# A change to a kernel

A Trainium2 kernel in raw Bass. Each change is traced through the code before it is run; then its result is given, and at the end why.

## The inputs

From the reference program:

~~~python
kernel_name = 'mk_gps_d2_gnn_r16_a771d1'
~~~

The reference program's inputs, by name, type and shape:

~~~text
x: float32 [625, 1024]
src: int32 [20000]
dst: int32 [20000]
edge_type_8: int32 [20000]
L0_gnn_weight: float32 [8, 1024, 1024]
L0_gnn_root: float32 [1024, 1024]
L0_gnn_bias: float32 [1024]
L0_gnn_w_gate: float32 [2048, 1024]
L0_gnn_b_gate: float32 [1024]
L0_mix_Wq: float32 [1024, 1024]
L0_mix_bq: float32 [1024]
L0_mix_Wk: float32 [1024, 1024]
L0_mix_bk: float32 [1024]
L0_mix_Wv: float32 [1024, 1024]
L0_mix_bv: float32 [1024]
L0_mix_Wo: float32 [1024, 1024]
L0_mix_bo: float32 [1024]
L0_ffn_q_nw: float32 [255, 1024]
L0_ffn_q_nb: float32 [255]
L0_ffn_q_w1: float32 [256, 1024, 16]
L0_ffn_q_b1: float32 [256, 16]
L0_ffn_q_w2: float32 [256, 16, 1024]
L0_ffn_q_b2: float32 [256, 1024]
L0_ffn_k_nw: float32 [255, 1024]
L0_ffn_k_nb: float32 [255]
L0_ffn_k_w1: float32 [256, 1024, 16]
L0_ffn_k_b1: float32 [256, 16]
L0_ffn_k_w2: float32 [256, 16, 1024]
L0_ffn_k_b2: float32 [256, 1024]
L0_ffn_v_nw: float32 [255, 1024]
L0_ffn_v_nb: float32 [255]
L0_ffn_v_w1: float32 [256, 1024, 16]
L0_ffn_v_b1: float32 [256, 16]
L0_ffn_v_w2: float32 [256, 16, 1024]
L0_ffn_v_b2: float32 [256, 1024]
L0_ffn_f_nw: float32 [255, 1024]
L0_ffn_f_nb: float32 [255]
L0_ffn_f_w1: float32 [256, 1024, 16]
L0_ffn_f_b1: float32 [256, 16]
L0_ffn_f_w2: float32 [256, 16, 1024]
L0_ffn_f_b2: float32 [256, 1024]
L1_gnn_W: float32 [1024, 1024]
L1_gnn_b: float32 [1024]
L1_mix_Wq: float32 [1024, 1024]
L1_mix_bq: float32 [1024]
L1_mix_Wk: float32 [1024, 1024]
L1_mix_bk: float32 [1024]
L1_mix_Wv: float32 [1024, 1024]
L1_mix_bv: float32 [1024]
L1_mix_Wo: float32 [1024, 1024]
L1_mix_bo: float32 [1024]
L1_ffn_index_b: int32 [128]
L1_ffn_index_t: int32 [128]
L1_ffn_sw1: float32 [512, 1024]
L1_ffn_sb1: float32 [512]
L1_ffn_sw2: float32 [512, 1024]
L1_ffn_sb2: float32 [512]
L1_ffn_sw3: float32 [1024, 512]
L1_ffn_sb3: float32 [1024]
L1_ffn_s_ln_g: float32 [512]
L1_ffn_s_ln_b: float32 [512]
L1_ffn_sg_w: float32 [1, 1024]
L1_ffn_sg_b: float32 [1]
L1_ffn_eg_w: float32 [8, 1024]
L1_ffn_eg_b: float32 [8]
L1_ffn_exp_bias: float32 [8]
L1_ffn_ew1: float32 [8, 512, 1024]
L1_ffn_eb1: float32 [8, 512]
L1_ffn_ew2: float32 [8, 512, 1024]
L1_ffn_eb2: float32 [8, 512]
L1_ffn_ew3: float32 [8, 1024, 512]
L1_ffn_eb3: float32 [8, 1024]
L1_ffn_sel_ln_g: float32 [512]
L1_ffn_sel_ln_b: float32 [512]
~~~

## The kernel

This version passes the check below. Parts that the changes do not touch are left out, as marked.

~~~python
from contextlib import ExitStack
import numpy as np
import concourse.bass as bass
from concourse import mybir
F32 = mybir.dt.float32
BF16 = mybir.dt.bfloat16
F32R = mybir.dt.float32r
I32 = mybir.dt.int32
U32 = mybir.dt.uint32
U16 = mybir.dt.uint16
F16 = mybir.dt.float16
ALU = mybir.AluOpType
ACT = mybir.ActivationFunctionType
AX_X = mybir.AxisListType.X
N = 625
T = 125
NT = N // T
HC = 313
NC2 = 2 * HC
D = 1024
P = 128
KC = D // P
R = 8
# ... lines 24 to 28 left out
LEAVES = 256
LEAF_W = 16
DEPTH = 8
GROUP_LEAVES = P // LEAF_W
GROUPS = LEAVES // GROUP_LEAVES
STEPS = GROUPS + NT - 1
# ... lines 35 to 37 left out
HID = 512
HK = HID // P
RING = 8
# ... lines 41 to 45 left out
COLS = {}
_at = 0
# ... lines 48 to 54 stand in the diff
    _at += _n
NCOLS = _at
# ... lines 57 to 64 stand in the diff
BESIDE = [("q0", m) for m in range(4, 8)] + [("o0", m) for m in range(8)] + [("root", m) for m in range(8)]
def packs_beside(name, m):
    if (name, m) not in BESIDE:
        return range(0)
    at = BESIDE.index((name, m))
    return range(at * PACKS // len(BESIDE), (at + 1) * PACKS // len(BESIDE))
AT, SLOT, JOB = {}, [], {}
def _job(name, i, slot):
    AT[name, i] = len(SLOT)
    JOB.setdefault(name, len(SLOT))
    SLOT.append(slot)
_next = 0
# ... lines 77 to 87 stand in the diff
                     ("coef", 1), ("scat", 8)]):
    for _i in range(_n):
# ... lines 90 to 97 left out
        if (_name, _i) == ("gate_x", 1):
            _job("sums", 0, _next)
# ... lines 100 to 108 stand in the diff
class Count:
    def __init__(self, n=0):
# ... lines 111 to 113 left out
    def next(self, by=1):
        self.n += by
        return self.now()
    def now(self):
        return self.turn + self.n if not isinstance(self.turn, int) else self.n + self.turn
    def before(self, n):
# ... lines 120 to 128 left out
def gps_kernel(nc, x_tok, xT, wts, tree_w, tree_b2, tree_tab, edges, cols, mix_rows, head_rows, tree, ident_in, gate_cols, gate_rows, eb12, eb3,
# ... lines 130 to 132 left out
    with ctx:
# ... lines 134 to 139 left out
        def sem(name):
# ... lines 141 to 147 stand in the diff
        asum = sb("asum", [P, NT, NC2])
        tmp_a = sb("tmp_a", [P, 1024])
        tmp_b = sb("tmp_b", [P, 1024])
        mu = sb("mu", [P, NC2])
        rstd = sb("rstd", [P, NC2])
        ident = sb("ident", [P, P])
        ones = sb("ones", [P, P])
        col = sb("col", [P, NCOLS])
        tree_sb = sb("tree_sb", [P, 2, LEAVES], BF16)
# ... lines 157 to 159 left out
        iota_n = sb("iota_n", [P, NC2])
# ... lines 161 to 163 left out
        def tok(b):
            return big[0:T, b, :].rearrange("p (t d) -> p t d", t=NT)
        X, XN, B2, B3, B4, B5, B6 = (feat(i) for i in range(7))
# ... lines 167 to 207 left out
        def halves(ap):
            return ap.rearrange("p (h c) -> p h c", h=2)
        def pair(j, rows=P):
# ... lines 211 to 213 left out
        product_ready = sem("product_ready")
        psum_free = [sem(f"psum_free{i}") for i in range(PAIRS)]
        operands_ready = sem("operands_ready")
# ... lines 217 to 247 left out
        out_ready = sem("out_ready")
# ... lines 249 to 260 stand in the diff
        xn_back = sem("xn_back")
# ... lines 262 to 284 stand in the diff
        onehot = small[:, 18:26]
# ... lines 286 to 295 left out
        leaf_c = small[0:T, 88:93]
        key_c = small[0:T, 93:98]
        rank_c = small[0:T, 98:103]
        cnt = small[:, 103:105]
        upto = small[:, 105:107]
# ... lines 301 to 306 left out
        mix_rows_sb = [big[0:1, 4, 0:2048], big[0:1, 5, 0:2048]]
        bd = big[:, 6, 3040:3040 + KC * P].rearrange("p (h c) -> p h c", h=KC)
# ... lines 309 to 316 stand in the diff
        moe_x = big[:, 3, 3072:4096].rearrange("p (k m) -> p k m", k=KC)
        hot_tok = big[0:T, 3, 4096:4096 + NT * P].rearrange("p (t m) -> p t m", t=NT)
# ... lines 319 to 333 left out
        def await_taken(eng, n):
            for s in range(PAIRS):
                if uses(n, s):
                    eng.wait_ge(psum_free[s], uses(n, s))
        def await_one(eng, n):
            eng.wait_ge(psum_free[SLOT[n]], uses(n, SLOT[n]) + 1)
# ... lines 340 to 395 left out
        def _(pool):
# ... lines 397 to 418 left out
            pool.dma_start(X, xT).then_inc(x_in, 16)
            await_taken(pool, JOB["ln0_back4"] + 1)
            pool.dma_start(xn_dram, XN).then_inc(xn_spilled, 16)
            pool.wait_ge(xn_rows_spilled, 16)
            await_taken(pool, JOB["kv0"] + KC)
            pool.dma_start(tok(3), xn_rows_dram).then_inc(xn_rows_back, 16)
            await_taken(pool, AT["o0", KC - 1] + 1)
            pool.dma_start(res_dram, X).then_inc(res_spilled, 16)
# ... lines 427 to 431 left out
            def bias_rows(layer):
# ... lines 433 to 489 stand in the diff
            for dst, src in moe_loads:
                pool.dma_start(dst, src).then_inc(rows_in, 16)
        @block.tensor
        def _(pe):
# ... lines 494 to 496 left out
            def mm(o, lhsT, rhs, start, stop, inc=None):
                ins = pe.matmul(o, lhsT, rhs, start=start, stop=stop)
                if inc is not None:
                    ins.then_inc(inc, 1)
                elif held[0]:
                    ins.then_inc(pieces_used, held[0])
                    held[0] = 0
                return ins
            def begin(n=None):
                n = job.n if n is None else n
                if uses(n, SLOT[n]):
                    pe.wait_ge(psum_free[SLOT[n]], job.before(n))
                return ps[SLOT[n]]
            def taken_all():
                await_taken(pe, job.n)
# ... lines 512 to 516 left out
            def feature_major(lhs_rhs, between=()):
                acc = begin(job.n + len(between))
                last = len(lhs_rhs) - 1
                for k, (lhsT, rhs) in enumerate(lhs_rhs):
                    for h in range(2):
                        mm(acc[0:lhsT.free_size(), 512 * h:512 * h + HC], lhsT,
                           rhs[:, HC * h:HC * (h + 1)], k == 0, k == last,
                           product_ready if (k, h) == (last, 1) else None)
                    if k < len(between):
                        count_pack(between[k])
                job.next()
# ... lines 528 to 538 left out
            def weight_block(act, n_out=8, name=None):
                for m in range(n_out):
                    w = next_piece()
                    feature_major([(w[:, P * k:P * (k + 1)], act[:, k, :]) for k in range(KC)],
                                  packs_beside(name, m))
                    held[0] += 1
# ... lines 545 to 585 left out
            def turn_back(b, t):
                acc = begin()
                for k in range(KC):
                    at = 512 * (k // 4) + T * (k % 4)
                    ins = pe.transpose(acc[:, at:at + T], tok(b)[:, t, P * k:P * (k + 1)], ident[0:T, 0:T])
                ins.then_inc(product_ready, 1)
                job.next()
# ... lines 593 to 645 left out
            for r in range(R):
# ... lines 647 to 651 left out
                for m in range(KC):
# ... lines 653 to 657 left out
                    for k in range(KC):
                        for w, part in ((high, 0), (high, 1), (low, 0)):
                            for h in range(2):
                                at = NC2 * k + HC * h
# ... lines 662 to 667 left out
            pe.wait_ge(operands_ready, stage("u"))
# ... lines 669 to 689 stand in the diff
                mm(acc[:, 1:2], tri, cnt[:, 1:2], False, True)
                for lt in range(2):
# ... lines 692 to 708 stand in the diff
                    acc = begin()
# ... lines 710 to 716 left out
                def output(parity, behind):
                    n = job.n - behind
                    pe.wait_ge(psum_free[SLOT[n]], job.before(n) + 1)
# ... lines 720 to 726 left out
                pe.wait_ge(operands_ready, stage(f"plan_{f}"))
# ... lines 728 to 737 left out
                for step in range(LOOPED, STEPS):
                    if step + 1 < STEPS:
# ... lines 740 to 756 stand in the diff
            for t in range(NT):
                await_one(pe, JOB["scores"] + t)
                acc = begin()
                for k in range(NT):
                    at = T * k if k < 4 else 512
                    ins = pe.transpose(acc[0:T, at:at + T], probs[:, t, T * k:T * (k + 1)],
                                       ident[0:T, 0:T])
# ... lines 764 to 780 stand in the diff
            for t in range(NT):
                acc = begin()
                for s in range(NT):
                    at = T * s if s < 4 else 512
                    ins = pe.transpose(acc[0:T, at:at + T], asum[0:T, s, T * t:T * (t + 1)],
                                       ident[0:T, 0:T])
                ins.then_inc(product_ready, 1)
# ... lines 788 to 795 left out
            pe.wait_ge(operands_ready, stage("x_mixed1"))
# ... lines 797 to 881 left out
        def _(act):
# ... lines 883 to 939 left out
            def tree_steps(f):
                func = ACT.Gelu if f == "f" else ACT.Relu
                fi = "qkvf".index(f)
                job = Count(JOB[f"steps_{f}"])
                def hidden(step, parity):
                    g = act.value_load(plan[0:1, fi, 0, bass.ds(step, 1)], min_val=0, max_val=GROUPS - 1)
                    act.wait_ge(product_ready, job.now() + 1)
                    act.activation(hid[:, parity, :], ps[SLOT[job.n]][:, 0:T], func,
                                   bias=col[:, bass.ds(g + COLS[f"{f}_b1"], 1)]).then_inc(from_scalar, 1)
                act.wait_ge(operands_ready, stage(f"plan_{f}"))
                hidden(0, 0)
                job.n += 1
                with act.Fori(0, LOOPED // UNROLL) as i:
                    job.enter(i, 2 * UNROLL)
                    for u in range(UNROLL):
                        hidden(i * UNROLL + (u + 1), (u + 1) % 2)
                        job.n += 2
                job.leave(LOOPED // UNROLL - 1, 2 * UNROLL)
                for step in range(LOOPED + 1, STEPS):
                    hidden(step, step % 2)
                    job.n += 2
# ... lines 961 to 970 stand in the diff
                for t in range(NT + 2):
                    if t < NT:
                        root_of_var(t)
# ... lines 974 to 980 stand in the diff
                act.activation(halves(dst[:, m, :]), halves(out_ready_at(j)[:])[:, :, 0:HC], ACT.Identity,
                               bias=col[:, COLS[bias] + m:COLS[bias] + m + 1]).then_inc(psum_free[SLOT[j]], 1)
            for m in range(KC):
                take_block("gate_x", m, B3, "gate_b")
            await_taken(act, JOB["gate_x"] + KC + 1)
            act.dma_start(gate_dram, B3).then_inc(gate_spilled, 16)
# ... lines 987 to 1009 left out
            for r in range(R):
# ... lines 1011 to 1018 left out
                else:
                    act.wait_ge(counts_done, 1)
                    act.dma_start(B4, res_dram).then_inc(res_back, 16)
                    act.dma_start(B6, xn_dram).then_inc(xn_back, 16)
# ... lines 1023 to 1025 left out
            for k in range(KC):
                act.wait_ge(to_scalar, told.next())
# ... lines 1028 to 1038 stand in the diff
            act.activation(dis, dis, ACT.Sqrt).then_inc(from_scalar, 1)
            mix_tokens(1)
# ... lines 1041 to 1044 left out
            for c in range(HK):
                j = JOB["shared"] + 2 * c
                act.wait_ge(product_ready, j + 1)
                if c >= 2:
                    out_taken(j - 3)
                act.activation(halves((tmp_a, tmp_b)[c % 2][:, 0:NC2]), pair(j), ACT.Silu,
                               bias=col[:, COLS["sb1"] + c:COLS["sb1"] + c + 1]).then_inc(psum_free[SLOT[j]], 1)
# ... lines 1052 to 1070 left out
        def _(v):
            job = Count()
            heard = Count()
            def product(rows=P):
                v.wait_ge(product_ready, job.now() + 1)
                p = pair(job.n, rows)
                job.next()
                return p
            def wide(rows=P):
                v.wait_ge(product_ready, job.now() + 1)
                p = ps[SLOT[job.n]][0:rows, :]
                job.next()
                return p
            def freed():
                return psum_free[SLOT[job.n - 1]]
            def scalar_done():
                v.wait_ge(from_scalar, heard.next())
            def bias(name, k=0):
                return col[:, COLS[name] + k:COLS[name] + k + 1]
# ... lines 1090 to 1190 left out
            def mix_query(layer, m):
                p = product()
                scalar_done()
                at = KC * (2 * layer + 1) + m
                v.scalar_tensor_tensor(halves(B2[:, m, :]), p, shifted[:, at:at + 1],
                                       halves(buffer(m)[:, 0:NC2]), ALU.add, ALU.max).then_inc(freed(), 1)
            def mix_apply(layer):
# ... lines 1198 to 1200 left out
                v.reciprocal(mu[0:HEADS, :], mu[0:HEADS, :]).then_inc(operands_ready, 1)
                for hp in range(KC):
                    v.wait_ge(psum_free[SLOT[job.n]], uses(job.n, SLOT[job.n]) + 1)
# ... lines 1204 to 1234 stand in the diff
                turn = turns[:, 0:GROUPS]
# ... lines 1236 to 1242 stand in the diff
                for k in range(NT - 1):
                    v.scalar_tensor_tensor(spare[k % 2], ends, float(T * (k + 1)), so_far, ALU.is_ge,
# ... lines 1245 to 1254 left out
                v.tensor_tensor(tile, iota_n[0:1, 0:STEPS], group, ALU.subtract)
# ... lines 1256 to 1270 stand in the diff
                def hidden(g, tile, parity):
                    scalar_done()
                    v.scalar_tensor_tensor(hid[:, 2 + parity, :], leaf_sorted[f][:, bass.ds(tile * T, T)],
                                           col[:, bass.ds(g + COLS["row_leaf"], 1)], hid[:, parity, :],
# ... lines 1275 to 1284 stand in the diff
                    heard.enter(i, UNROLL)
                    tile = load(1, i * UNROLL)
                    for u in range(UNROLL):
                        step = i * UNROLL + (u + 1)
                        after = load(1, step)
                        hidden(load(0, step), after, (u + 1) % 2)
                        output(tile)
                        v.drain()
                        tile = after
                job.leave(LOOPED // UNROLL - 1, 2 * UNROLL)
                heard.leave(LOOPED // UNROLL - 1, UNROLL)
                for step in range(LOOPED, STEPS):
                    if step + 1 < STEPS:
# ... lines 1298 to 1312 stand in the diff
            v.tensor_copy(edge_f, edge_i)
# ... lines 1314 to 1479 left out
            for m in range(KC):
# ... lines 1481 to 1485 left out
                v.tensor_tensor(X[:, m, :], B5[:, m, :], B4[:, m, :], ALU.add)
# ... lines 1487 to 1513 stand in the diff
                v.tensor_copy(probs[:, t, HC:N], s[:, 1, 0:N - HC])
# ... lines 1515 to 1520 left out
                v.reciprocal(row_sum[:, t:t + 1], row_sum[:, t:t + 1])
# ... lines 1522 to 1527 stand in the diff
                              p[:, 0:4 * T].rearrange("p (k c) -> p k c", k=4))
                v.tensor_copy(probsT[:, 4, T * t:T * (t + 1)], p[:, 512:512 + T]).then_inc(freed(), 1)
            for m in range(KC):
                add_product(XN, m)
            v.drain()
# ... lines 1533 to 1550 stand in the diff
            norm("ln2", 2)
            v.tensor_reduce(dis, asum[0:T, :, 0:N], AX_X, ALU.add)
# ... lines 1553 to 1563 left out
            ins.then_inc(operands_ready, 1)
# ... lines 1565 to 1727 left out
            v.engine_nop().then_inc(out_ready, 1)
# ... lines 1729 to 1736 left out
def columns(vec):
    return vec.reshape(-1, P).T
def tree_pieces(w1, w2):
    first = by_output(w1.transpose(1, 0, 2).reshape(D, LEAVES * LEAF_W))
    return interleave(first, by_row(w2.reshape(LEAVES * LEAF_W, D)))
def tree_tables():
# ... lines 1743 to 1750 stand in the diff
    return out
def tree_matrix():
    m = np.zeros((LEAVES, LEAVES), np.float32)
    for leaf in range(LEAVES):
        node = 0
        for level in range(DEPTH):
            right = leaf >> (DEPTH - 1 - level) & 1
            m[node, leaf] = 1.0 if right else -1.0
            node = 2 * node + 1 + right
    return m
def kernel(**a):
# ... lines 1762 to 1792 left out
    tables = {k: columns(v) for k, v in parts.items()}
    for f in "qkvf":
        tables[f"{f}_nb"] = columns(padded(a[f"L0_ffn_{f}_nb"]))
# ... lines 1796 to 1801 stand in the diff
    n_edges = a["src"].shape[0]
# ... lines 1803 to 1827 left out
    first = 8 + 8 * R + 16 + 32 + 6
# ... lines 1829 to 1833 left out
~~~

## The check

Each version is built for the chip and then run in the instruction-level simulator with its race detector on. The run must end, and the outputs must be finite and agree with the reference within bounds. A version can fail by a data race, a semaphore race, a deadlock, NaN or inf, wrong values, a read of memory that it has not written, or a refusal by the build. The simulator fills memory that was never written with NaN and refuses most reads of bytes that still belong to an earlier tile.

## Change 1, to the kernel above

~~~diff
--- before.py
+++ after.py
@@ -48,7 +48,7 @@
 for _name, _n in [("gnn0_b", 8), ("gate_b", 8), ("mix0_bq", 8), ("mix0_bo", 8),
                   ("q_nb", 2), ("k_nb", 2), ("v_nb", 2), ("f_nb", 2),
                   ("q_b1", GROUPS), ("k_b1", GROUPS), ("v_b1", GROUPS), ("f_b1", GROUPS),
-                  ("row_leaf", GROUPS),
+                  ("row_leaf", GROUPS), ("rights", 2),
                   ("gnn1_b", 8), ("mix1_bq", 8), ("mix1_bo", 8),
                   ("sb1", 4), ("sb2", 4), ("sb3", 8), ("ln_g", 4), ("ln_b", 4)]:
     COLS[_name] = _at
@@ -57,8 +57,12 @@
 def norm_jobs(name):
     order = ["in0", "in1", "in2", "back0", "in3", "back1", "in4", "back2", "back3", "back4"]
     return [(f"{name}_{k}", 1) for k in order]
-def route_jobs(f):
-    return [(f"nodes_{f}", 2), (f"leaves_{f}", 2), (f"order_{f}", 4)]
+def nodes_job(f):
+    return [(f"nodes_{f}", 2)]
+def leaf_jobs(f):
+    return [(f"leaves_{f}", 2), (f"key_{f}", 1), (f"leafc_{f}", 1), (f"upto_{f}", 1)]
+def order_jobs(f):
+    return [(f"order_{f}", 1), (f"sorted_{f}", 1)]
 def mix_jobs(layer):
     return [(f"k{layer}", 5), (f"v{layer}", 5), (f"kv{layer}", 8), (f"q{layer}", 8), (f"norm{layer}", 1),
             (f"apply{layer}", 16), (f"o{layer}", 8)]
@@ -77,11 +81,13 @@
 for _name, _n in ([(f"ln0_back{_t}", 1) for _t in range(NT)] + [("gate_x", 8)] + mix_jobs(0) + [("root", 8)]
                   + [(f"{k}{r}", n) for r in range(R) for k, n in (("cnt", 1), ("agg", 8), ("rel", 8))]
                   + [("gate", 8)]
-                  + norm_jobs("ln1") + route_jobs("q") + route_jobs("k") + route_jobs("v")
-                  + [("sort_q", 8), ("steps_q", 2 * STEPS), ("sort_k", 8), ("steps_k", 2 * STEPS),
-                     ("turn_q", 8), ("sort_v", 8), ("steps_v", 2 * STEPS), ("turn_k", 8)]
-                  + [("scores", 5), ("probsT", 5), ("att", 8), ("tokB", 5)] + route_jobs("f")
-                  + [("sort_f", 8), ("steps_f", 2 * STEPS), ("turn_f", 8)]
+                  + norm_jobs("ln1") + nodes_job("q") + nodes_job("k") + leaf_jobs("q") + nodes_job("v") + order_jobs("q")
+                  + leaf_jobs("k") + leaf_jobs("v") + order_jobs("k") + order_jobs("v")
+                  + [("sort_q", NT), ("steps_q", 2 * STEPS), ("sort_k", NT), ("steps_k", 2 * STEPS),
+                     ("turn_q", NT), ("sort_v", NT), ("steps_v", 2 * STEPS), ("turn_k", NT)]
+                  + [("scores", 5), ("probsT", 5), ("att", 8), ("tokB", 5)]
+                  + nodes_job("f") + leaf_jobs("f") + order_jobs("f")
+                  + [("sort_f", NT), ("steps_f", 2 * STEPS), ("turn_f", NT)]
                   + norm_jobs("ln2") + [("adjT", 5), ("rowsum", 1), ("agg_l1", 8), ("gcn", 8)] + mix_jobs(1)
                   + norm_jobs("ln3") + [("shared", 8), ("lns", 2), ("so", 8), ("gather", 1),
                      ("moe_sel", 1), ("onehotT", 1), ("eb3", 1), ("exp", 4 * EXPERTS), ("hit", 1),
@@ -100,9 +106,9 @@
             _next = (_next + 1) % PAIRS
 def uses(n, slot):
     return SLOT[:n].count(slot)
-ROUTE_STAGES = ("cnt", "pos", "cmp", "plan")
-STAGES = (["norm0", "u", "x_mixed"] + [f"{k}_{f}" for f in "qkv" for k in ROUTE_STAGES]
-          + ["post_q", "post_k", "y"] + [f"{k}_f" for k in ROUTE_STAGES] + ["post_f", "x_ffn0", "adj", "norm1m", "x_mixed1", "sh", "gather", "onehot"]
+STAGES = (["norm0", "u", "x_mixed", "perm_q", "passed_q", "plan_q", "found_q"]
+          + [f"{k}_{f}" for f in "kv" for k in ("perm", "passed", "plan")] + ["found_k", "found_v"]
+          + ["y", "y_rows"] + [f"{k}_f" for k in ("perm", "passed", "plan", "found")] + ["x_ffn0", "adj", "norm1m", "x_mixed1", "sh", "gather", "onehot"]
           + [f"z{e}" for e in range(EXPERTS)] + ["scatter"])
 def stage(name):
     return STAGES.index(name) + 1
@@ -141,7 +147,7 @@
             return ctx.enter_context(nc.semaphore(name))
         x_dram, res_dram, xn_dram = (nc.dram_tensor(n, (P, KC, NC2), F32).ap()
                                      for n in ("x_spill", "residual_spill", "xn_spill"))
-        in_dram = {f: nc.dram_tensor(f"sorted_in_{f}", (N, D), F32).ap() for f in "qkvf"}
+        rows_dram = {k: nc.dram_tensor(f"rows_{k}", (N, D), F32).ap() for k in ("xn", "y")}
         out_dram = {f: nc.dram_tensor(f"sorted_out_{f}", (N, D), F32).ap() for f in "qkvf"}
         big = sb("big", [P, 7, 5120])
         ring = [sb(f"ring{i}", [P, 1024]) for i in range(RING)]
@@ -249,12 +255,11 @@
         out_done = sem("out_done")
         tables_in = sem("tables_in")
         x_spilled = sem("x_spilled")
-        scattered = sem("scattered")
-        sorted_in = sem("sorted_in")
-        out_stored = sem("out_stored")
-        rows_back = [sem(f"rows_back{t}") for t in range(NT)]
-        b2_in = [sem(f"b2_in{u}") for u in range(2)]
-        b2_used = sem("b2_used")
+        rows_stored = {k: sem(f"rows_stored_{k}") for k in ("xn", "y")}
+        sorted_in = {f: sem(f"sorted_in_{f}") for f in "qkvf"}
+        b2_in = {f: sem(f"b2_in_{f}") for f in "qkvf"}
+        out_stored = {f: sem(f"out_stored_{f}") for f in "qkvf"}
+        rows_back = {f: sem(f"rows_back_{f}") for f in "qkvf"}
         x_back = sem("x_back")
         gate_back = sem("gate_back")
         res_back = sem("res_back")
@@ -262,23 +267,28 @@
         shared = sb("hid_plan_heads", [P, 1024])
         hid = shared[:, 0:4 * T].rearrange("p (a t) -> p a t", a=4)
         plan = shared[0:1, 512:512 + 8 * STEPS].bitcast(I32).rearrange("p (f a s) -> p f a s", f=4, a=2)
+        order_i = shared[:, 808:828].bitcast(I32).rearrange("p (f t) -> p f t", f=4)
         head_of = shared[0:HEADS, :]
         rank_i = sb("rank_i", [P, 4, NT], I32)
         leaf_i = sb("leaf_i", [P, 4, NT], I32)
-        route = big[:, 5, :]
-        mask = route[:, 0:2 * NC2].rearrange("p (a n) -> p a n", a=2)
-        signs = route[:, 1280:1280 + NC2].bitcast(BF16).rearrange("p (a n) -> p a n", a=2)
-        key_row = route[:, 2048:2048 + NC2]
-        passed = route[:, 2800:2800 + NC2].bitcast(BF16).rearrange("p (a n) -> p a n", a=2)
-        meet = route[0:1, 3500:3500 + STEPS * (GROUPS - 1)].rearrange("p (i g) -> p i g", i=STEPS)
+        route = {f: big[:, 4 if f == "k" else 5, :] for f in "qkvf"}
+        mask = {f: route[f][:, 0:NC2].bitcast(BF16).rearrange("p (a n) -> p a n", a=2) for f in "qkvf"}
+        signs = {f: route[f][:, 640:640 + NC2].bitcast(BF16).rearrange("p (a n) -> p a n", a=2) for f in "qkvf"}
+        passed = {f: route[f][:, 1280:1280 + NC2].bitcast(BF16).rearrange("p (a n) -> p a n", a=2) for f in "qkvf"}
+        key_row = {f: route[f][:, 1920:1920 + NC2] for f in "qkvf"}
+        perm = {f: route[f][0:T, 2560:2560 + NT * HC].bitcast(BF16).rearrange("p (t n) -> p t n", t=NT)
+                for f in "qkvf"}
+        id_cols = {f: route[f][0:T, 4200:4208].bitcast(BF16)[:, 0:3 * NT].rearrange("p (t c) -> p t c", t=NT)
+                   for f in "qkvf"}
+        meet = big[0:1, 6, 0:STEPS * (GROUPS - 1)].rearrange("p (i g) -> p i g", i=STEPS)
         tab = big[:, 6, 1280:1280 + 512]
         tri = tab[:, 0:P]
-        leaf_wide = tab[:, P:3 * P].rearrange("p (a c) -> p a c", a=2)
+        leaf_wide = tab[:, P:2 * P].bitcast(BF16).rearrange("p (a c) -> p a c", a=2)
         below = tab[:, 3 * P:3 * P + 2 * GROUPS].rearrange("p (a g) -> p a g", a=2)
         ones_bf = tab[:, 448:512].bitcast(BF16)
-        leaf_sorted = {"q": big[:, 6, 0:NC2], "k": big[:, 6, 640:640 + NC2], "v": mu[:], "f": mu[:]}
-        out_tok = {"q": tok(5), "k": tok(0), "v": tok(5), "f": tok(5)}
-        out_flat = {"q": big[0:T, 5, :], "k": big[0:T, 0, :], "v": big[0:T, 5, :], "f": big[0:T, 5, :]}
+        leaf_sorted = {"q": mu[:], "k": rstd[:], "v": tmp_a[:, 0:NC2], "f": mu[:]}
+        out_slot = {"q": 0, "k": 2, "v": 5, "f": 2}
+        back_slot = {"q": 0, "k": 2, "v": 0, "f": 3}
         token_id = small[:, 0:NT]
         dis = small[0:T, 5:5 + NT]
         leaf_less = small[:, 10:18]
@@ -309,8 +319,8 @@
         key_sum = big[:, 6, 4064:4064 + KC * HEADS].rearrange("p (h c) -> p h c", h=KC)
         head_sums = big[:, 6, 3040:4192]
         k_tok, v_tok = (tok(2), tok(3)), (tok(3), tok(4))
-        probs = big[0:T, 5, 0:NT * NC2].rearrange("p (t n) -> p t n", t=NT)
-        probsT = big[0:T, 4, 0:NT * NC2].rearrange("p (t n) -> p t n", t=NT)
+        probs = big[0:T, 4, 0:NT * NC2].rearrange("p (t n) -> p t n", t=NT)
+        probsT = big[0:T, 2, 0:NT * NC2].rearrange("p (t n) -> p t n", t=NT)
         adjT = big[0:T, 3, 0:NT * NC2].rearrange("p (t n) -> p t n", t=NT)
         sh = big[:, 3, 0:HK * NC2].rearrange("p (k n) -> p k n", k=HK)
         sh_sq = big[:, 5, 0:HK * NC2].rearrange("p (k n) -> p k n", k=HK)
@@ -433,57 +443,67 @@
                 pool.wait_ge(rows_free, layer + 1)
                 pool.dma_start(mix_rows_sb[layer], mix_rows[layer:layer + 1, :]).then_inc(rows_in, 16)
                 pool.dma_start(head_of, head_rows).then_inc(rows_in, 16)
-            def scatter(f):
+            def rows_out(k, b):
+                pool.dma_start(rows_dram[k].rearrange("(t p) d -> p t d", p=T), tok(b)
+                               ).then_inc(rows_stored[k], 16)
+            def gather_sorted(f):
                 fi = "qkvf".index(f)
-                pool.wait_ge(operands_ready, stage(f"pos_{f}"))
                 for t in range(NT):
                     pool.indirect_dma_start(
-                        in_dram[f], bass.IndirectOffsetOnAxis(ap=rank_i[0:T, fi, t:t + 1].bitcast(U32), axis=0),
-                        tok(2)[:, t, 0:D], None).then_inc(scattered, 16)
-                pool.wait_ge(scattered, 16 * NT * (fi + 1))
-            def load_sorted(f):
-                pool.dma_start(tok(3)[:, :, 0:D], in_dram[f].rearrange("(t p) d -> p t d", p=T)
-                               ).then_inc(sorted_in, 16)
+                        tok(3)[:, t, :], None, rows_dram["y" if f == "f" else "xn"],
+                        bass.IndirectOffsetOnAxis(ap=order_i[0:T, fi, t:t + 1].bitcast(U32), axis=0)
+                    ).then_inc(sorted_in[f], 16)
+            def gather_b2(f):
+                fi = "qkvf".index(f)
+                for t in range(NT):
+                    pool.indirect_dma_start(
+                        tok(out_slot[f])[:, t, :], None, tree_b2[fi],
+                        bass.IndirectOffsetOnAxis(ap=leaf_i[0:T, fi, t:t + 1].bitcast(U32), axis=0)
+                    ).then_inc(b2_in[f], 16)
             def rows_to_tokens(f):
                 fi = "qkvf".index(f)
-                await_taken(pool, JOB[f"steps_{f}"] + 2 * STEPS)
-                pool.dma_start(out_dram[f].rearrange("(t p) d -> p t d", p=T), out_tok[f]
-                               ).then_inc(out_stored, 16)
-                pool.wait_ge(out_stored, 16 * (fi + 1))
-                if f in "kv":
-                    before = "turn_q" if f == "k" else "turn_k"
-                    await_taken(pool, JOB[before] + 8)
+                for t in range(NT):
+                    await_one(pool, JOB[f"steps_{f}"] + min(2 * (GROUPS + t), 2 * STEPS - 1))
+                    pool.dma_start(out_dram[f][T * t:T * (t + 1), :], tok(out_slot[f])[:, t, :]
+                                   ).then_inc(out_stored[f], 16)
+                pool.wait_ge(out_stored[f], 16 * NT)
                 for t in range(NT):
                     pool.indirect_dma_start(
-                        tok(2)[:, t, 0:D], None, out_dram[f],
+                        tok(back_slot[f])[:, t, :], None, out_dram[f],
                         bass.IndirectOffsetOnAxis(ap=rank_i[0:T, fi, t:t + 1].bitcast(U32), axis=0)
-                    ).then_inc(rows_back[t], 16)
-                    at = fi * NT + t
-                    if at >= 2:
-                        pool.wait_ge(b2_used, at - 1)
-                    pool.indirect_dma_start(
-                        (tmp_a, tmp_b)[at % 2][0:T, :], None, tree_b2[fi],
-                        bass.IndirectOffsetOnAxis(ap=leaf_i[0:T, fi, t:t + 1].bitcast(U32), axis=0)
-                    ).then_inc(b2_in[at % 2], 16)
+                    ).then_inc(rows_back[f], 16)
             pool.wait_ge(operands_ready, stage("x_mixed"))
             pool.dma_start(x_dram, X).then_inc(x_spilled, 16)
             pool.dma_start(tab, tree_tab).then_inc(tables_in, 16)
-            scatter("q")
-            load_sorted("q")
-            scatter("k")
-            scatter("v")
-            await_taken(pool, JOB["sort_q"] + 8)
-            load_sorted("k")
+            await_taken(pool, JOB["ln1_back4"] + 1)
+            rows_out("xn", 2)
+            pool.wait_ge(operands_ready, stage("found_q"))
+            pool.wait_ge(rows_stored["xn"], 16)
+            gather_sorted("q")
+            pool.wait_ge(x_spilled, 16)
+            gather_b2("q")
+            pool.wait_ge(operands_ready, stage("found_k"))
+            gather_b2("k")
+            await_taken(pool, JOB["sorted_v"] + 1)
+            gather_b2("v")
+            await_taken(pool, JOB["sort_q"] + NT)
+            gather_sorted("k")
             rows_to_tokens("q")
-            await_taken(pool, JOB["sort_k"] + 8)
-            load_sorted("v")
+            await_taken(pool, JOB["sort_k"] + NT)
+            gather_sorted("v")
             rows_to_tokens("k")
+            await_taken(pool, JOB["turn_q"] + NT)
+            rows_to_tokens("v")
+            await_taken(pool, JOB["att"] + 8)
             pool.dma_start(X, x_dram).then_inc(x_back, 16)
-            rows_to_tokens("v")
-            pool.wait_ge(operands_ready, stage("y"))
             pool.dma_start(tab, tree_tab).then_inc(tables_in, 16)
-            scatter("f")
-            load_sorted("f")
+            pool.wait_ge(operands_ready, stage("y_rows"))
+            rows_out("y", 2)
+            pool.wait_ge(rows_stored["y"], 16)
+            pool.wait_ge(operands_ready, stage("found_f"))
+            gather_sorted("f")
+            gather_b2("f")
+            await_taken(pool, JOB["sort_f"] + NT)
             rows_to_tokens("f")
             bias_rows(1)
             pool.wait_ge(rows_free, 3)
@@ -669,21 +689,21 @@
             weight_block(B2)
             pe.wait_ge(operands_ready, stage("x_mixed"))
             norm("ln1", 2)
-            def route_ffn(f):
-                weight_block(XN, 2)
-                taken_all()
+            def route_leaves(f):
+                for nt in range(2):
+                    await_one(pe, JOB[f"nodes_{f}"] + nt)
                 for lt in range(2):
-                    feature_major([(tree_sb[:, nt, P * lt:P * (lt + 1)], signs[:, nt, :])
+                    feature_major([(tree_sb[:, nt, P * lt:P * (lt + 1)], signs[f][:, nt, :])
                                    for nt in range(2)])
-                taken_all()
-                feature_major([(leaf_wide[:, lt, :], mask[:, lt, :]) for lt in range(2)])
+                for lt in range(2):
+                    await_one(pe, JOB[f"leaves_{f}"] + lt)
+                feature_major([(leaf_wide[:, lt, :], mask[f][:, lt, :]) for lt in range(2)])
                 acc = begin()
                 for t in range(NT):
                     for lt in range(2):
-                        mm(acc[0:T, t:t + 1], mask[:, lt, T * t:T * (t + 1)], leaf_wide[:, lt, 0:1],
+                        mm(acc[0:T, t:t + 1], mask[f][:, lt, T * t:T * (t + 1)], leaf_wide[:, lt, 0:1],
                            lt == 0, lt == 1, product_ready if (t, lt) == (NT - 1, 1) else None)
                 job.next()
-                pe.wait_ge(operands_ready, stage(f"cnt_{f}"))
                 acc = begin()
                 mm(acc[:, 0:1], tri, cnt[:, 0:1], True, True)
                 mm(acc[:, 1:2], ones[:], cnt[:, 0:1], True, False)
@@ -692,17 +712,19 @@
                     mm(acc[0:1, 512:512 + GROUPS], cnt[:, lt:lt + 1], below[:, lt, :], lt == 0, lt == 1,
                        product_ready if lt else None)
                 job.next()
-                pe.wait_ge(operands_ready, stage(f"cmp_{f}"))
-                feature_major([(ones_bf, passed[:, lt, :]) for lt in range(2)])
+            def route_order(f):
+                pe.wait_ge(operands_ready, stage(f"perm_{f}"))
+                acc = begin()
+                for s in range(NT):
+                    for t in range(NT):
+                        mm(acc[0:T, 3 * s:3 * s + 3], perm[f][:, t, T * s:T * (s + 1)], id_cols[f][:, t, :],
+                           t == 0, t == NT - 1, product_ready if (s, t) == (NT - 1, NT - 1) else None)
+                job.next()
+                pe.wait_ge(operands_ready, stage(f"passed_{f}"))
+                feature_major([(ones_bf, passed[f][:, lt, :]) for lt in range(2)])
             def turn_rows(b):
-                for m in range(KC):
-                    acc = begin()
-                    for t in range(NT):
-                        at = T * t if t < 4 else 512
-                        ins = pe.transpose(acc[:, at:at + T], tok(b)[:, t, P * m:P * (m + 1)],
-                                           ident[0:T, 0:T])
-                    ins.then_inc(product_ready, 1)
-                    job.next()
+                for t in range(NT):
+                    turn_back(b, t)
             def tree_steps(f):
                 fi = "qkvf".index(f)
                 def hidden(step):
@@ -740,17 +762,24 @@
                         hidden(step + 1)
                     output(step % 2, 2)
             pe.wait_ge(tables_in, 16)
+            weight_block(XN, 2)
+            weight_block(XN, 2)
+            route_leaves("q")
+            weight_block(XN, 2)
+            route_order("q")
+            route_leaves("k")
+            route_leaves("v")
+            route_order("k")
+            route_order("v")
             for f in "qkv":
-                route_ffn(f)
-            for f in "qkv":
-                pe.wait_ge(sorted_in, 16 * ("qkv".index(f) + 1))
+                if f == "v":
+                    pe.wait_ge(rows_back["q"], 16 * NT)
+                    turn_rows(back_slot["q"])
+                pe.wait_ge(sorted_in[f], 16 * NT)
                 turn_rows(3)
                 tree_steps(f)
-                if f == "k":
-                    pe.wait_ge(operands_ready, stage("post_q"))
-                    turn_rows(2)
-            pe.wait_ge(operands_ready, stage("post_k"))
-            turn_rows(2)
+            pe.wait_ge(rows_back["k"], 16 * NT)
+            turn_rows(back_slot["k"])
             taken_all()
             for t in range(NT):
                 feature_major([(B6[:, k, T * t:T * (t + 1)], B3[:, k, :]) for k in range(KC)])
@@ -764,17 +793,20 @@
                 ins.then_inc(product_ready, 1)
                 job.next()
             taken_all()
+            pe.wait_ge(rows_back["v"], 16 * NT)
             for m in range(KC):
-                feature_major([(tok(2)[:, t, P * m:P * (m + 1)], probsT[:, t, :]) for t in range(NT)])
+                feature_major([(tok(0)[:, t, P * m:P * (m + 1)], probsT[:, t, :]) for t in range(NT)])
             pe.wait_ge(operands_ready, stage("y"))
             to_token_major(XN)
             pe.wait_ge(tables_in, 32)
-            route_ffn("f")
-            pe.wait_ge(sorted_in, 64)
+            weight_block(XN, 2)
+            route_leaves("f")
+            route_order("f")
+            pe.wait_ge(sorted_in["f"], 16 * NT)
             turn_rows(3)
             tree_steps("f")
-            pe.wait_ge(operands_ready, stage("post_f"))
-            turn_rows(2)
+            pe.wait_ge(rows_back["f"], 16 * NT)
+            turn_rows(back_slot["f"])
             pe.wait_ge(operands_ready, stage("x_ffn0"))
             norm("ln2", 2)
             pe.wait_ge(operands_ready, stage("adj"))
@@ -961,10 +993,9 @@
             def root_of_var(t, of=ln_scale):
                 act.wait_ge(to_scalar, told.next())
                 act.activation(of[t % 2], of[t % 2], ACT.Sqrt).then_inc(from_scalar, 1)
-            def take_back(name, t):
-                j = JOB[f"{name}_back{t}"]
+            def take_turned(j, dst, t):
                 p = out_ready_at(j)
-                act.activation(XN[:, :, T * t:T * (t + 1)].rearrange("p (h k) n -> p h k n", h=2),
+                act.activation(dst[:, :, T * t:T * (t + 1)].rearrange("p (h k) n -> p h k n", h=2),
                                halves(p[:])[:, :, 0:4 * T].rearrange("p h (k n) -> p h k n", k=4),
                                ACT.Copy).then_inc(psum_free[SLOT[j]], 1)
             def norm(name, twice=False):
@@ -974,7 +1005,7 @@
                         if twice:
                             root_of_var(t)
                     if t >= 2:
-                        take_back(name, t - 2)
+                        take_turned(JOB[f"{name}_back{t - 2}"], XN, t - 2)
             norm("ln0")
             def take_block(name, m, dst, bias):
                 j = AT[name, m]
@@ -1028,11 +1059,20 @@
                 act.activation(B3[:, k, :], B2[:, k, :], ACT.Tanh).then_inc(from_scalar, 1)
             norm("ln1", twice=True)
             for f in "qkv":
+                if f == "v":
+                    for t in range(NT):
+                        take_turned(JOB["turn_q"] + t, B6, t)
+                for t in range(NT):
+                    take_turned(JOB[f"sort_{f}"] + t, B4, t)
                 tree_steps(f)
+            for t in range(NT):
+                take_turned(JOB["turn_k"] + t, B3, t)
             for t in range(NT):
                 act.wait_ge(to_scalar, told.next())
                 act.activation(probs[:, t, 0:N], probs[:, t, 0:N], ACT.Exp, bias=row_max[:, t:t + 1],
                                scale=D ** -0.5, accum_out=row_sum[:, t:t + 1]).then_inc(from_scalar, 1)
+            for t in range(NT):
+                take_turned(JOB["sort_f"] + t, B4, t)
             tree_steps("f")
             norm("ln2")
             act.wait_ge(to_scalar, told.next())
@@ -1204,31 +1244,37 @@
                     job.next()
                     v.tensor_tensor(halves(B2[:, hp, :]), product(), halves(buffer(hp)[:, 0:NC2]),
                                     ALU.mult).then_inc(freed(), 1)
-            def route_ffn(f):
+            def route_signs(f):
+                assert job.n == JOB[f"nodes_{f}"]
+                v.tensor_scalar(halves(signs[f][:, 0, :]), product(), bias(f"{f}_nb", 0), 0.0, ALU.add,
+                                ALU.is_gt)
+                first = freed()
+                v.tensor_scalar(halves(signs[f][:, 1, :]), product(), bias(f"{f}_nb", 1), 0.0, ALU.add,
+                                ALU.is_gt)
+                v.drain()
+                v.memset(signs[f][:, :, N:NC2], 0.5).then_inc(freed(), 1)
+                v.engine_nop().then_inc(first, 1)
+            def route_leaves(f):
                 fi = "qkvf".index(f)
-                for nt in range(2):
-                    v.tensor_scalar(halves(tmp_a[:, 0:NC2]), product(), bias(f"{f}_nb", nt), 0.0,
-                                    ALU.add, ALU.is_gt)
-                    v.drain()
-                    v.tensor_scalar(signs[:, nt, :], tmp_a[:, 0:NC2], 2.0, -1.0, ALU.mult,
-                                    ALU.add).then_inc(freed(), 1)
-                    v.drain()
                 for lt in range(2):
-                    v.tensor_scalar(halves(mask[:, lt, :]), product(), float(DEPTH), None,
-                                    ALU.is_equal).then_inc(freed(), 1)
-                v.drain()
-                v.tensor_reduce(cnt, mask[:, :, 0:N], AX_X, ALU.add).then_inc(operands_ready, 1)
-                v.scalar_tensor_tensor(halves(key_row), product(), 1024.0, halves(iota_n[:]), ALU.mult,
+                    v.tensor_scalar(halves(mask[f][:, lt, :]), product(), bias("rights", lt), 0.0,
+                                    ALU.is_equal, ALU.add,
+                                    accum_out=cnt[:, lt:lt + 1]).then_inc(freed(), 1)
+                v.scalar_tensor_tensor(halves(key_row[f]), product(), 1024.0, halves(iota_n[:]), ALU.mult,
                                        ALU.add).then_inc(freed(), 1)
+                v.tensor_copy(id_cols[f][:, :, 0], token_id[0:T, 0:1].broadcast_to([T, NT]))
+                v.tensor_copy(id_cols[f][:, :, 1], iota_n[0:T, 0:NT])
                 v.tensor_copy(leaf_c, wide(T)[:, 0:NT]).then_inc(freed(), 1)
                 v.drain()
+                v.tensor_copy(id_cols[f][:, :, 2], leaf_c)
                 v.scalar_tensor_tensor(key_c, leaf_c, 1024.0, token_id[0:T, :], ALU.mult, ALU.add)
-                v.tensor_copy(leaf_i[0:T, fi, :], leaf_c)
                 v.drain()
                 for t in range(NT):
-                    v.tensor_scalar(tmp_b[0:T, 0:N], key_row[0:T, 0:N], key_c[:, t:t + 1], 0.0,
+                    v.tensor_scalar(perm[f][:, t, 0:N], key_row[f][0:T, 0:N], key_c[:, t:t + 1], 0.0,
                                     ALU.is_lt, ALU.add, accum_out=rank_c[:, t:t + 1])
-                    v.drain()
+                v.drain()
+                for t in range(NT):
+                    v.tensor_scalar(perm[f][:, t, :], iota_n[0:T, :], rank_c[:, t:t + 1], None, ALU.is_equal)
                 v.tensor_copy(rank_i[0:T, fi, :], rank_c).then_inc(operands_ready, 1)
                 p = wide()
                 v.tensor_copy(upto, p[:, 0:2])
@@ -1236,7 +1282,7 @@
                 v.tensor_copy(turn, p[0:1, 512:512 + GROUPS]).then_inc(freed(), 1)
                 v.drain()
                 for lt in range(2):
-                    ins = v.tensor_scalar(passed[:, lt, :], iota_n[:], upto[:, lt:lt + 1], None, ALU.is_ge)
+                    ins = v.tensor_scalar(passed[f][:, lt, :], iota_n[:], upto[:, lt:lt + 1], None, ALU.is_ge)
                 ins.then_inc(operands_ready, 1)
                 ends, spare = turn, [turns[:, GROUPS:2 * GROUPS], turns[:, 2 * GROUPS:3 * GROUPS]]
                 so_far = iota_n[0:1, 0:GROUPS]
@@ -1256,15 +1302,22 @@
                 v.drain()
                 v.tensor_copy(plan[:, fi, :, :], turns[:, 0:2 * STEPS].rearrange(
                     "p (a i) -> p a i", a=2)).then_inc(operands_ready, 1)
+            def route_order(f):
+                fi = "qkvf".index(f)
+                assert job.n == JOB[f"order_{f}"]
+                found = wide(T)[:, 0:3 * NT].rearrange("p (t c) -> p t c", t=NT)
+                v.tensor_copy(leaf_i[0:T, fi, :], found[:, :, 2])
+                v.tensor_copy(key_c, found[:, :, 0])
+                v.drain()
+                v.scalar_tensor_tensor(key_c, found[:, :, 1], float(T), key_c, ALU.mult,
+                                       ALU.add).then_inc(freed(), 1)
+                v.drain()
+                v.tensor_copy(order_i[0:T, fi, :], key_c).then_inc(operands_ready, 1)
                 v.tensor_copy(halves(leaf_sorted[f]), product()).then_inc(freed(), 1)
                 v.drain()
-            def take_turned(dst):
-                for m in range(KC):
-                    p = wide()
-                    v.tensor_copy(dst[:, m, 0:4 * T], p[:, 0:4 * T])
-                    v.tensor_copy(dst[:, m, 4 * T:N], p[:, 512:512 + T]).then_inc(freed(), 1)
             def tree_steps(f):
                 fi = "qkvf".index(f)
+                out_rows = big[0:T, out_slot[f], :]
                 def load(which, step):
                     return v.value_load(plan[0:1, fi, which, bass.ds(step, 1)], min_val=0,
                                         max_val=(GROUPS, NT)[which] - 1)
@@ -1275,10 +1328,10 @@
                                            ALU.is_equal, ALU.mult).then_inc(psum_free[SLOT[job.n]], 1)
                     job.next()
                 def output(tile):
-                    acc = out_flat[f][:, bass.ds(tile * D, D)]
+                    acc = out_rows[:, bass.ds(tile * D, D)]
                     v.tensor_tensor(acc, wide(T), acc, ALU.add).then_inc(freed(), 1)
-                v.memset(out_flat[f], 0.0)
-                v.drain()
+                assert job.n == JOB[f"steps_{f}"]
+                v.wait_ge(b2_in[f], 16 * NT)
                 hidden(load(0, 0), load(1, 0), 0)
                 with v.Fori(0, LOOPED // UNROLL) as i:
                     job.enter(i, 2 * UNROLL)
@@ -1298,15 +1351,6 @@
                         hidden(load(0, step + 1), load(1, step + 1), (step + 1) % 2)
                     output(load(1, step))
                     v.drain()
-            def add_b2(f):
-                fi = "qkvf".index(f)
-                for t in range(NT):
-                    at = fi * NT + t
-                    v.wait_ge(rows_back[t], 16 * (fi + 1))
-                    v.wait_ge(b2_in[at % 2], 16 * (at // 2 + 1))
-                    row = tok(2)[:, t, 0:D]
-                    v.tensor_tensor(row, row, (tmp_a, tmp_b)[at % 2][0:T, :], ALU.add).then_inc(b2_used, 1)
-                v.drain()
             v.memset(ones[:], 1.0).then_inc(ones_ready, 1)
             v.memset(no_record, -1.0).then_inc(blank_ready, 1)
             v.wait_ge(edges_in, 32)
@@ -1487,27 +1531,25 @@
             v.drain()
             v.engine_nop().then_inc(operands_ready, 1)
             norm("ln1", 2, twice=True)
-            for f in "qkv":
-                route_ffn(f)
-            take_turned(B4)
+            route_signs("q")
+            route_signs("k")
+            route_leaves("q")
+            route_signs("v")
+            route_order("q")
+            route_leaves("k")
+            route_leaves("v")
+            route_order("k")
+            route_order("v")
+            job.next(NT)
             tree_steps("q")
-            take_turned(B4)
-            v.wait_ge(x_spilled, 16)
+            job.next(NT)
             tree_steps("k")
-            add_b2("q")
-            v.engine_nop().then_inc(operands_ready, 1)
-            take_turned(B6)
-            take_turned(B4)
-            v.wait_ge(out_stored, 16)
+            job.next(2 * NT)
             tree_steps("v")
-            add_b2("k")
-            v.engine_nop().then_inc(operands_ready, 1)
+            v.wait_ge(product_ready, JOB["turn_k"] + 1)
             v.memset(B3[:, :, N:NC2], 0.0)
-            v.drain()
-            take_turned(B3)
-            add_b2("v")
-            v.wait_ge(out_stored, 48)
-            v.memset(big[0:T, 4, :], 0.0)
+            job.next(NT)
+            assert job.n == JOB["scores"]
             for t in range(NT):
                 s = product(T)
                 v.tensor_copy(probs[:, t, 0:HC], s[:, 0, :])
@@ -1522,6 +1564,7 @@
                 v.drain()
                 v.tensor_scalar(probs[:, t, 0:N], probs[:, t, 0:N], row_sum[:, t:t + 1], None,
                                 ALU.mult).then_inc(freed(), 1)
+            v.memset(probsT[:, :, N:NC2], 0.0)
             for t in range(NT):
                 p = wide(T)
                 v.tensor_copy(probsT[:, 0:4, T * t:T * (t + 1)],
@@ -1533,18 +1576,18 @@
             v.engine_nop().then_inc(operands_ready, 1)
             take_token_major(2)
             v.drain()
-            route_ffn("f")
-            take_turned(B4)
-            tree_steps("f")
+            v.engine_nop().then_inc(operands_ready, 1)
+            route_signs("f")
+            route_leaves("f")
+            route_order("f")
             v.wait_ge(x_back, 16)
             for k in range(KC):
                 v.tensor_tensor(X[:, k, :], X[:, k, :], XN[:, k, :], ALU.add)
-            add_b2("f")
-            v.engine_nop().then_inc(operands_ready, 1)
-            for k in range(KC):
-                p = wide()
-                v.tensor_tensor(X[:, k, 0:4 * T], p[:, 0:4 * T], X[:, k, 0:4 * T], ALU.add)
-                v.tensor_tensor(X[:, k, 4 * T:N], p[:, 512:512 + T], X[:, k, 4 * T:N],
+            job.next(NT)
+            tree_steps("f")
+            for t in range(NT):
+                rows = X[:, :, T * t:T * (t + 1)].rearrange("p (h k) n -> p h k n", h=2)
+                v.tensor_tensor(rows, halves(wide())[:, :, 0:4 * T].rearrange("p h (k n) -> p h k n", k=4), rows,
                                 ALU.add).then_inc(freed(), 1)
             v.drain()
             v.engine_nop().then_inc(operands_ready, 1)
@@ -1743,8 +1786,11 @@
     leaf = np.arange(P)
     out = np.zeros((P, 512), np.float32)
     out[:, 0:P] = leaf[:, None] <= leaf[None, :]
+    wide = out[:, P:2 * P].copy().view(np.uint16)
     for lt in range(2):
-        out[:, P * (lt + 1):P * (lt + 2)] = (leaf + P * lt)[:, None]
+        wide[:, P * lt:P * (lt + 1)] = ((leaf + P * lt).astype(np.float32).view(np.uint32) >> 16)[:, None]
+    out[:, P:2 * P] = wide.view(np.float32)
+    for lt in range(2):
         out[:, 3 * P + GROUPS * lt:3 * P + GROUPS * (lt + 1)] = (
             (leaf + P * lt)[:, None] < GROUP_LEAVES * (np.arange(GROUPS) + 1))
     out.view(np.uint32)[:, 448:512] = 0x3F803F80
@@ -1796,6 +1842,7 @@
         tables[f"{f}_b1"] = columns(a[f"L0_ffn_{f}_b1"].reshape(-1))
     tables["row_leaf"] = (np.arange(P)[:, None] // LEAF_W
                           + GROUP_LEAVES * np.arange(GROUPS)[None, :]).astype(np.float32)
+    tables["rights"] = columns((tree_matrix() > 0).sum(0).astype(np.float32))
     cols = np.concatenate([tables[n] for n in COLS], 1)
     xT = np.concatenate([a["x"].T, np.zeros((D, NC2 - N), a["x"].dtype)], 1)
     xT = xT.reshape(KC, P, NC2).transpose(1, 0, 2)
~~~

### Trace

1. Hunks in order.
- COLS gains `("rights", 2)`. Job lists split into nodes, leaf and order jobs; sort and turn jobs go from 8 to NT=5. STAGES is renamed.
- `in_dram` becomes `rows_dram`. Semaphores become per-f: `sorted_in`, `b2_in`, `out_stored`, `rows_back`.
- Route buffers go to big 5 (big 4 for k), with `mask` now in bf16, `meet` to big 6, `order_i` to shared 808:828. `leaf_sorted` moves to mu, rstd, tmp_a. `probs` moves to big 4 and `probsT` to big 2.
- Pool: scatters become gathers, and b2 is gathered straight into the output slots.
- PE: `route_leaves`, `route_order`, token-wise `turn_rows`.
- ACT: `take_turned` takes sort_* and turn_q, turn_k.
- DVE: `route_signs`, bf16 masks with accum, `job.next(NT)` skips, a moved B3 memset, a changed residual add.
- Host: bf16 leaf table and the rights column.

2. Job order. The list gives nodes_q, nodes_k, leaves q (2), key, leafc, upto, nodes_v, order_q, sorted_q, leaf k, leaf v, order k, order v. PE runs two weight blocks, `route_leaves("q")`, a weight block, `route_order("q")`, then k, v, k, v. DVE runs signs q, signs k, leaves q, signs v, order q, then the same tail. They match. DVE skips 5 before steps_q, 5 before steps_k, 10 (turn_q, sort_v) before steps_v and 5 (turn_k) before scores, which agrees with the list.

3. Stage order. DVE increments perm_q, passed_q, plan_q, found_q; perm/passed/plan for k and then for v; found_k, found_v; y, y_rows; the four f stages; x_ffn0. STAGES lists exactly that.

4. Do 0/1 signs still find the leaf? The sum of m·s reaches `rights` only if every right node has s=1 and every left node s=0. `rights` comes from `(tree_matrix() > 0).sum(0)`, two columns of 128. Since `cnt` now accumulates all 626 columns, does column 625 count? Signs there are 0.5, so the sum is 0.5(2r-8) = r-4, never r. It contributes 0.

5. Is `cnt` ordered now that the cnt stage is gone? It is the `accum_out` of the instruction that carries `then_inc(freed(), 1)`, and PE does `await_one(pe, JOB[f"leaves_{f}"] + lt)` for both lt before reading it. Ordered. The signs pad memset increments the second node job's semaphore, and PE awaits both node jobs.

6. Layout of the route area, in words: mask 0:626, signs 640:1266, passed 1280:1906, key_row 1920:2546, perm 2560:4125, id_cols 4200:4208. All are disjoint. `meet` is 36*31 = 1116, below tab at 1280. `plan` ends at 800, `order_i` starts at 808. signs v overwrites signs q only after DVE has taken leaves_q.

7. Permutation. `perm[p,t,n]` is 1 where n is the rank of token T*t+p. The matmul yields (p, t, leaf) at each sorted position; all values are at most 255 and exact in bf16. `order_i` = t*125+p. The five groups in one bank run one after the other, so a `first_mm` of a later group clears only bits of finished ones, as the Trainium skill's PSUM page describes. Both operands are bf16 on 125 partitions. Legal.

8. Early stores in `rows_to_tokens`. tile = step - group with group ≤ 31, so tile t is last written by step 31+t. output(s) is job 2s+2, except the last, 71. t=0 gives 64 = output(31); t=3 gives 70 = output(34); t=4 gives min(72,71) = 71. Correct.

9. Slots. q: `gather_b2("q")` into slot 0 follows `x_spilled`; q returns to slot 0 after `out_stored["q"]` reaches 80. v returns there after turn_q is taken. k: slot 2 is written after `rows_stored["xn"]`. v: slot 5 is written after sorted_v is taken, when perm and passed are dead. Slot 3 is regathered after sort_q, then sort_k, are taken. Pool gathers k before blocking on steps_q, so PE gets `sorted_in["k"]`; no cycle there.

10. ACT writes to B4 and B6. B4 (sort_q) overwrites route k, whose last PE reads precede sort_q's product. B6 (turn_q) overwrites meet and tab; turn_q needs rows_back q, which needs steps_q taken by DVE, after every route. Ordered.

11. The moved B3 memset. DVE now has `v.wait_ge(product_ready, JOB["turn_k"] + 1)`, `v.memset(B3[:, :, N:NC2], 0.0)`, `job.next(NT)`, then `s = product(T)` in the scores loop. Formerly the memset was followed by a drain and `take_turned(B3)` on DVE, whose `then_inc(freed(), 1)` covered it. Does anything carry the new memset to PE? It has no `then_inc`, and the turn_k jobs are taken by ACT: `take_turned(JOB["turn_k"] + t, B3, t)` increments psum_free without waiting on DVE's memset.

12. Does PE read those bytes? Scores run `feature_major([(B6[:, k, T*t:T*(t+1)], B3[:, k, :]) ...])`, whose second half is `rhs[:, 313:626]`, so column 625 of each k is read: exactly the memset columns. PE's wait before it is `taken_all()`, satisfied by ACT's five turn_k increments and by DVE increments from steps_v and earlier, all before the memset in DVE order. `begin()` for the first four scores waits on the same older uses. DVE's first increment after the memset is for scores job 0 itself, after PE has already read B3 for that job. So no path leads from the memset to PE's reads for the first four scores, and none from those reads to the memset. This is an unordered write and read of SBUF on two engines.

13. Is the memset safe on its other side? The turn_k product implies PE finished sort_v's reads of tok(3), and ACT writes only columns 0:N. That side closes; step 12's does not.

14. Remaining places. The `probsT` pad memset precedes the probsT copies, which increment psum_free, and PE then runs `taken_all()`; ordered. For f, `rows_out("y", 2)` waits y_rows, and slot 2 is refilled after `rows_stored["y"]`. X is reloaded after att is taken, when tok(0) is done. The residual add matches turn_back's layout 512*(k//4)+T*(k%4).

15. Weighing. Routing, counts, slots and stages hold. The one fault is DVE's memset of B3 column 625 against PE's score matmuls. It is missing from the ordering on every schedule; values would survive, since only the pad column is affected. The forecast is that the race detector reports it.

Verdict before the run: it fails with a data race (chance of passing: 8 in 100).

### Result

The version failed with a data race.

~~~text
RaceCondition: Single-core race (core 0)
READ(big) without proper synchronization with prior op WRITE(big) which is DVE instruction #1372, but this READ is only synchronized with DVE instructions through #1371.
Prior Instruction I-21475 : DVE Memset wait:S[product_ready]>=609 out=[dt.float32@big_set+15985:[[35840, 128], [626, 8]]] mode=Const constant=0 
Current Instruction I-11205 :  PE Matmult out=[dt.float32@pair2_set+512:[[1024, 125], [1, 313]]] in=[dt.float32@big_set+15673:[[35840, 128], [1, 313]], dt.float32@big_set+30720:[[35840, 128], [1, 125]]] start_tensor_calc=True stop_tensor_calc=False tile_size=(128, 128) tile_position=(0, 0) 
~~~

## Trying a fix

Step 12 found this fault. DVE instruction #1372 is `v.memset(B3[:, :, N:NC2], 0.0)`, behind the wait for 609; PE's I-11205 is a score matmul on columns 313:626, ordered only through #1371. A repair must place the memset between the `sort_v` reads and DVE increments PE already awaits.

~~~diff
--- before.py
+++ after.py
@@ -1546,7 +1546,7 @@
             tree_steps("k")
             job.next(2 * NT)
+            v.wait_ge(product_ready, JOB["steps_v"])
+            v.memset(B3[:, :, N:NC2], 0.0)
             tree_steps("v")
-            v.wait_ge(product_ready, JOB["turn_k"] + 1)
-            v.memset(B3[:, :, N:NC2], 0.0)
             job.next(NT)
             assert job.n == JOB["scores"]
~~~

`JOB["steps_v"]` products mean that PE has finished all five `sort_v` transposes of `tok(3)`, so the memset overwrites nothing live. The drains and `psum_free` increments of `tree_steps("v")` follow it, and PE's `taken_all()` before the scores waits for them. ACT later writes only columns 0:N. No cycle arises, since `tree_steps("v")` needs later products anyway. The remaining risk is a second race in the large change that this one hid. Chance of passing: 82 in 100.

The patched version passed the check.

The patched version passed, so the missing order is confirmed as the fault; it was not run on a chip. The patch cures it. The memset now stands ahead of the steps of `v` instead of behind the wait for `turn_k`; the rest of the change stays. Giving the memset an increment that PE awaits before the scores would also serve, so "must place" in the try is too strict. "All five `sort_v` transposes" is false: `sort_v` has five jobs of `KC` = 8 transposes each, 40 in all.

## Why change 1 failed

The deciding rule is read off the code: a write that another engine reads must carry, or be ordered before, an increment that its reader awaits, directly or through another engine. An increment that another engine makes for its evacuation does not cover the write unless that engine has waited for it, directly or through another engine. Before the change, a drain and DVE's own `take_turned(B3)` with `then_inc(freed(), 1)` followed the memset.

The access is unordered on a chip as well. By the code the result is likely unharmed: column 625 feeds only the product column that `s[:, 1, 0:N - HC]` leaves out.

The trace in hindsight. Steps 11 and 12 decided it and hold. Recounted and right: `output(s)` is job 2s+2, with the last at 71; `meet` takes 36*31 = 1116; `perm` ends at 4125; `plan` ends at 800. The patched version differs from the failing one only in the memset's place and its wait, so its pass settles for the simulator the doubts of steps 4 to 10 and 14 on routing, slots, early stores and the other pads, taken together. Step 15's claim that values survive was not run, but the copies that drop the pad column support it.

To carry over. When the evacuation of a product moves to another engine, look for small writes, such as a pad memset, that stayed behind on the old engine. Name the increment of that old engine, on the write itself or on an engine instruction or drain after it, which the reader awaits, directly or through another engine, before it reads those bytes.
